# A change to a kernel

A Trainium2 kernel in raw Bass. Each change is traced through the code before it is run; then its result is given, and at the end why.

## The inputs

From the reference program:

~~~python
kernel_name = 'mk_metaformer_d2_conv_nhwc768_r4_8c67d3'
~~~

The reference program's inputs, by name, type and shape:

~~~text
x: float32 [1, 16, 16, 192]
L0_conv_w_qkv: float32 [192, 576]
L0_conv_b_qkv: float32 [576]
L0_conv_w_o: float32 [192, 192]
L0_conv_b_o: float32 [192]
L0_conv_rel_pos_h: float32 [31, 16]
L0_conv_rel_pos_w: float32 [31, 16]
L0_ffn_router_W: float32 [8, 192]
L0_ffn_gate_W_0: float32 [432, 192]
L0_ffn_gate_W_1: float32 [528, 192]
L0_ffn_gate_W_2: float32 [624, 192]
L0_ffn_gate_W_3: float32 [752, 192]
L0_ffn_gate_W_4: float32 [896, 192]
L0_ffn_gate_W_5: float32 [1088, 192]
L0_ffn_gate_W_6: float32 [1312, 192]
L0_ffn_gate_W_7: float32 [1584, 192]
L0_ffn_up_W_0: float32 [432, 192]
L0_ffn_up_W_1: float32 [528, 192]
L0_ffn_up_W_2: float32 [624, 192]
L0_ffn_up_W_3: float32 [752, 192]
L0_ffn_up_W_4: float32 [896, 192]
L0_ffn_up_W_5: float32 [1088, 192]
L0_ffn_up_W_6: float32 [1312, 192]
L0_ffn_up_W_7: float32 [1584, 192]
L0_ffn_down_W_0: float32 [192, 432]
L0_ffn_down_W_1: float32 [192, 528]
L0_ffn_down_W_2: float32 [192, 624]
L0_ffn_down_W_3: float32 [192, 752]
L0_ffn_down_W_4: float32 [192, 896]
L0_ffn_down_W_5: float32 [192, 1088]
L0_ffn_down_W_6: float32 [192, 1312]
L0_ffn_down_W_7: float32 [192, 1584]
L1_conv_qkv_w: float32 [576, 192]
L1_conv_qkv_b: float32 [576]
L1_conv_proj_w: float32 [192, 192]
L1_conv_proj_b: float32 [192]
L1_ffn_gate_w: float32 [8, 192]
L1_ffn_gate_b: float32 [8]
L1_ffn_w1: float32 [8, 768, 192]
L1_ffn_b1: float32 [8, 768]
L1_ffn_w2: float32 [8, 192, 768]
L1_ffn_b2: float32 [8, 192]
~~~

## The kernel

This version passes the check below. Parts that the changes do not touch are left out, as marked.

~~~python
from contextlib import ExitStack
import concourse.bass as bass
import numpy as np
from concourse import mybir
P = 128
F32 = mybir.dt.float32
F32R = mybir.dt.float32r
BF16 = mybir.dt.bfloat16
ALU = mybir.AluOpType
ACT = mybir.ActivationFunctionType
AX_X = mybir.AxisListType.X
TOK = 256
TT = TOK // P
GRID = 16
C = 192
# ... lines 16 to 19 left out
SLOT = 32
HB = P // SLOT
HG = HEADS // HB
# ... lines 23 to 26 left out
JOBS = 2 * TOK // SLOTS
# ... lines 28 to 32 left out
REL = 2 * GRID - 1
REL_W = GRID - 1 + P
E = 8
HID0 = [432, 528, 624, 752, 896, 1088, 1312, 1584]
HID1 = 4 * C
BANK = 512
TILES0 = [-(-h // P) for h in HID0]
SIZE0 = [3 * h + n * C for h, n in zip(HID0, TILES0)]
OFF0 = [sum(SIZE0[:e]) for e in range(E + 1)]
TILES1 = HID1 // P
SIZE1 = HID1 + HID1 // 2 + TILES1 * C
W_Q, W_K, W_V, W_OUT, W_ROUTER = 0, QK, 2 * QK, 2 * QK + C, 2 * QK + 2 * C
W_END = W_ROUTER + E
B_V, B_O, B_GATE = 0, C, 2 * C
B_END = B_GATE + E
C_QK = 3 * P + 4 + E
CONST_W = C_QK + 2 * 2 * HG
# ... lines 50 to 56 stand in the diff
    with ExitStack() as ctx:
        def sb(name, shape, dtype=F32):
            return ctx.enter_context(nc.sbuf_tensor(name, [P] + shape, dtype))
        def sem(name):
            return ctx.enter_context(nc.semaphore(name))
        w0 = sb("w0", [OFF0[E]])
        att = sb("att", [2, W_END])
        par = sb("par", [2, B_END])
# ... lines 65 to 69 left out
        bias_qk = const[:, C_QK:CONST_W].rearrange("p (l g) -> p l g", l=2)
# ... lines 71 to 88 left out
        used = [0]
        def carve(n):
            used[0] += n
            return scratch[:, used[0] - n:used[0]]
        qT = carve(HG * TOK).rearrange("p (g t) -> p g t", g=HG)
        v1 = sb("v1", [TT, HEADS, SLOT])
        neg_max = sb("neg_max", [HEADS, TT])
# ... lines 96 to 101 stand in the diff
                    for i in range(2))
        o_sum = sb("o_sum", [TT, HEADS])
        o_tok = sb("o_tok", [TT, C])
        oT = sb("oT", [2, TOK])
        used[0] = 0
        chosen = parts[:].rearrange("p a g t -> p (a g t)")[:, 0:TT * E * SLOTS].rearrange("p (t e s) -> p t e s", t=TT, e=E)
        xn_parts = parts[:].rearrange("p a g t -> p (a g t)")[:, TT * E * SLOTS:TT * E * SLOTS + 2 * TT * C]
# ... lines 109 to 116 left out
        fetched = carve(TT * 2 * C).rearrange("p (i c) -> p i c", i=TT * 2)
# ... lines 118 to 120 left out
        def carve_w0(*shape):
            n = int(np.prod(shape))
# ... lines 123 to 125 left out
        JOB_ROOMS = 2
# ... lines 127 to 144 left out
        job_regs = ctx.enter_context(nc.sbuf_tensor("job_regs", [1, 1 + JOBS], mybir.dt.int32))
        count = sb("count", [E])
        place = sb("place", [TT, E])
        over_place = sb("over_place", [TT])
        counts = ctx.enter_context(nc.sbuf_tensor("counts", [1, E + 1], mybir.dt.int32))
# ... lines 150 to 161 left out
        pick_gate = sb("pick_gate", [TT * 2])
# ... lines 163 to 167 left out
        bank = [ctx.enter_context(nc.psum_tensor(f"bank{i}", [P, BANK], F32)) for i in range(8)]
        x_landed, const_landed, par_landed, rel_landed = (sem(s) for s in ("x_landed", "const_landed", "par_landed", "rel_landed"))
        k_landed, q_landed, rest_landed, att_landed = (sem(s) for s in ("k_landed", "q_landed", "rest_landed", "att_landed"))
        e0_landed = [sem(f"e0_landed{i}") for i in range(E)]
        e1_landed = [sem(f"e1_landed{i}") for i in range(E)]
        bias_landed = sem("bias_landed")
        ones_set, zeros_set = sem("ones_set"), sem("zeros_set")
        vec_step = sem("vec_step")
# ... lines 176 to 181 stand in the diff
        scores_psum, max_ready, probs_ready = sem("scores_psum"), sem("max_ready"), sem("probs_ready")
        probsT_psum, probsT_vec, probsT_act = sem("probsT_psum"), sem("probsT_vec"), sem("probsT_act")
        o_copied, o_turned = sem("o_copied"), sem("o_turned")
        o_psum, o_ready, oT_psum, oT_ready = sem("o_psum"), sem("o_ready"), sem("oT_psum"), sem("oT_ready")
        proj_psum, x_added, x_ready = sem("proj_psum"), sem("x_added"), sem("x_ready")
        router_sum_psum, router_ready = sem("router_sum_psum"), sem("router_ready")
        top_ready, mean_ready = sem("top_ready"), sem("mean_ready")
        logit_psum, logit_ready, exp_ready = sem("logit_psum"), sem("logit_ready"), sem("exp_ready")
        gate_ready = sem("gate_ready")
        combT_psum, combT_ready, bias2_psum = sem("combT_psum"), sem("combT_ready"), sem("bias2_psum")
        acc_ready = sem("acc_ready")
        xn_rounded, xn_split = sem("xn_rounded"), sem("xn_split")
        picked, place_psum, place_ready, counts_ready = sem("picked"), sem("place_psum"), sem("place_ready"), sem("counts_ready")
        chosen_ready, weighted_ready = sem("chosen_ready"), sem("weighted_ready")
        xe_psum, xe_act, xe_vec = sem("xe_psum"), sem("xe_act"), sem("xe_vec")
        weightedT_psum, weightedT_act, weightedT_vec = sem("weightedT_psum"), sem("weightedT_act"), sem("weightedT_vec")
        moe_done = sem("moe_done")
        rows_landed = [sem(f"rows_landed{layer}") for layer in range(2)]
        fetched_landed = [sem(f"fetched_landed{layer}") for layer in range(2)]
        rows_ready = sem("rows_ready")
        redo_step, stats_redone, rstd_redone, xn_redone = (sem(s) for s in ("redo_step", "stats_redone", "rstd_redone", "xn_redone"))
        def stream_sems(name):
            return {s: sem(f"{s}_{name}") for s in
                    ("up_psum", "silu_ready", "hidden_vec", "hidden_act", "hidden_used", "y_ready", "combined")}
        main = [stream_sems(f"main{layer}") for layer in range(2)]
        over = [None] + [stream_sems(f"over{i}") for i in range(1, PASSES)]
        over_chosen, over_gathered, over_x = ([None] + [sem(f"{s}{i}") for i in range(1, PASSES)]
                                              for s in ("over_chosen", "over_gathered", "over_x"))
        zeros_job, jobs_ready, job_picked, job_gathered, job_x = (
            sem(s) for s in ("zeros_job", "jobs_ready", "job_picked", "job_gathered", "job_x"))
# ... lines 212 to 218 stand in the diff
                      for ss in steps_of_layer]
        main_steps = [range(first_step[layer][E]) for layer in range(2)]
        def hidden_by_act(layer, n):
            return layer == 1 and n % 2 == 1
        def hidden_counts(layer, n):
            act = n // 2 if layer == 1 else 0
            return n - act, act
        def wait_hidden(eng, layer, sems, n):
            vec, act = hidden_counts(layer, n + 1)
            if hidden_by_act(layer, n):
                eng.wait_ge(sems["hidden_act"], act)
            else:
                eng.wait_ge(sems["hidden_vec"], vec)
# ... lines 232 to 245 left out
        def largest_count(eng):
            eng.wait_ge(counts_ready, 1)
            return eng.value_load(counts[0:1, E:E + 1], min_val=0, max_val=TOK)
        def extra_passes(eng, most, body, skipped, i=1):
            for e in range(E):
                n = eng.value_load(counts[0:1, e:e + 1], min_val=0, max_val=TOK)
                with eng.If(n > i * SLOTS):
                    body(i, e)
                with eng.Else():
                    for s, k in skipped(i, e):
                        if k:
                            eng.drain().then_inc(s, k)
            if i + 1 < PASSES:
                with eng.If(most > (i + 1) * SLOTS):
                    extra_passes(eng, most, body, skipped, i + 1)
        def jobs(eng, body, otherwise):
            eng.wait_ge(jobs_ready, 1)
            number = eng.value_load(job_regs[0:1, 0:1], min_val=0, max_val=JOBS)
            def rest(k):
# ... lines 265 to 275 stand in the diff
        def bias1_of(e, u, t):
            at = u * STEPS1 + t
            return bias1[:, e * TILES1 + at:e * TILES1 + at + 1] if e < E else job_bias[:, e - E, at:at + 1]
        def steps_of(layer, e):
            return range(first_step[layer][e], first_step[layer][e + 1])
        def turned_by_act(n):
            return n % 3 == 2
        def wait_probsT(eng, n):
            if turned_by_act(n):
                eng.wait_ge(probsT_act, (n + 1) // 3)
            else:
                eng.wait_ge(probsT_vec, n + 1 - (n + 1) // 3)
        block = ctx.enter_context(nc.Block())
        @block.sync
        def _(sp):
# ... lines 291 to 315 left out
            def load_job(k):
# ... lines 317 to 321 left out
                at = job_weights_at[k % JOB_ROOMS]
                sp.dma_start(w0[:, at:at + SIZE1], experts1[:, bass.ds(expert, 1), :].rearrange("p e c -> p (e c)")).then_inc(job_landed[k], 16)
            store_rows(1, range(2))
            jobs(sp, load_job, lambda k: store_rows(1, range(2, DIRECT)) if k <= JOB_ROOMS else None)
            sp.wait_ge(x_ready, 4)
# ... lines 327 to 329 left out
        def _(pool):
# ... lines 331 to 339 left out
            for n in range(4):
# ... lines 341 to 361 left out
                else:
# ... lines 363 to 369 left out
                    for e in range(DIRECT, E):
                        for t in range(TT):
                            nc.gpsimd.tensor_scalar(weighted[:, t, e - DIRECT, :], places, place[:, t, e:e + 1], gate[:, t, e:e + 1],
                                                    ALU.is_equal, ALU.mult).then_inc(weighted_ready, 1)
                    if layer == 0:
                        pool.wait_ge(xn_ready, xn_count(1))
                        pool.wait_ge(xnT_psum, 2)
                        nc.gpsimd.tensor_tensor(acc, x[:], xn[:], ALU.add).then_inc(acc_ready, 1)
                    pool.wait_ge(rows_ready, layer + 1)
                    pool.wait_ge(rows_landed[layer], 16 * (DIRECT + 1))
                    for i in range(TT * 2):
                        nc.gpsimd.indirect_dma_start(fetched[:, i], None, memory_rows[layer],
                                                     bass.IndirectOffsetOnAxis(ap=row_index[:, i:i + 1], axis=0)).then_inc(fetched_landed[layer], 16)
        @block.scalar
        def _(act):
# ... lines 385 to 391 left out
            def copy_o(layer, g):
                act.wait_ge(o_psum, layer * HEADS + (g + 1) * HB)
                act.wait_ge(q_split, HG * (layer + 1))
                nc.scalar.copy(qT[:, g, :], bank[6 + g % 2][:, 0:TOK]).then_inc(o_copied, 1)
# ... lines 396 to 398 left out
            def stream(layer, sems, ns, main_layer=None):
                for n in ns:
# ... lines 401 to 406 left out
                    elif hidden_by_act(layer, n):
# ... lines 408 to 410 left out
                        for u in range(2):
                            ins = nc.scalar.activation(hidden[:, n % RING, u], up_bank(n)[:, u], ACT.Relu, bias=bias1_of(e, u, t))
# ... lines 413 to 417 left out
            for layer in range(2):
                norm_T(2 * layer)
                act.wait_ge(const_landed, 16)
                act.wait_ge(q_psum, layer + 1)
                order = [(g, which) for which in range(2) for g in range(HG)] if layer == 0 else [(g, which) for g in range(HG) for which in range(2)]
                for g, which in order:
                    part, done = ((qT, q_ready), (q_round, q_rounded))[which]
# ... lines 425 to 430 stand in the diff
                        nc.scalar.activation(rows, bank[5 + half][:, 0:HG * P].rearrange("p (r g c) -> p r g c", r=8, g=HG),
                                             ACT.Copy, scale=small[:, 1:2]).then_inc(rel_half, 1)
                for h in range(HEADS + 2):
                    if h < HEADS:
                        head = layer * HEADS + h
                        act.wait_ge(max_ready, head + 1)
                        if head >= HB:
# ... lines 438 to 442 left out
                        for t in range(TT):
                            nc.scalar.activation(probs[:, h % HB, t, :], bank[h % HB][:, t * TOK:(t + 1) * TOK], ACT.Exp,
                                                 bias=neg_max[:, h, t:t + 1]).then_inc(probs_ready, 1)
# ... lines 446 to 463 left out
                for t in range(TT):
                    nc.scalar.activation(xn[:, t, :], x[:, t, :], ACT.Identity, bias=minus_mean[:, t:t + 1],
                                         scale=rstd[:, t:t + 1]).then_inc(xn_ready, 1)
                act.wait_ge(top_ready, layer + 1)
                for t in range(TT):
                    nc.scalar.activation(ex[:, t], logit[:, t], ACT.Exp, bias=neg_top[:, t:t + 1],
# ... lines 470 to 473 left out
                for batch in range(2):
                    act.wait_ge(xe_psum, 4 * layer + 2 * batch + 1)
                    nc.scalar.copy(xe_hi[:, 4 * batch:4 * batch + 4], bank[2 * batch][:, 0:4 * SLOTS].rearrange("p (e s) -> p e s", e=4)).then_inc(xe_act, 1)
# ... lines 477 to 481 left out
                if layer == 0:
                    with act.If(most > SLOTS):
# ... lines 484 to 489 left out
        def _(dve):
            steps = [0]
            def step(ins):
                steps[0] += 1
                ins.then_inc(vec_step, 1)
                dve.wait_ge(vec_step, steps[0])
# ... lines 496 to 499 left out
            def norm(n):
# ... lines 501 to 511 left out
                nc.vector.tensor_scalar(var_eps[:], mean_var[:, :, 1], LN_EPS[n], None, ALU.add).then_inc(stats_ready, 1)
# ... lines 513 to 516 left out
                if n % 2 == 1:
                    nc.vector.scalar_tensor_tensor(minus_mean[:], mean_var[:, :, 0], -1.0, rstd[:], ALU.mult, ALU.mult).then_inc(mean_ready, 1)
                    dve.wait_ge(scores_psum, (n // 2 + 1) * HEADS)
                for t in range(TT):
                    ins = nc.vector.tensor_scalar((xn_hi if n % 2 == 1 else xn)[:, t, :], x[:, t, :], mean_var[:, t, 0:1], rstd[:, t:t + 1],
                                                  ALU.subtract, ALU.mult)
# ... lines 523 to 526 left out
            def redo_norm():
                for t in range(TT):
                    nc.vector.tensor_tensor(x[:, t, :], acc[:, t], bank[4][:, t * C:(t + 1) * C], ALU.add).then_inc(redo_step, 1)
# ... lines 530 to 536 left out
                nc.vector.tensor_scalar(var_eps[:], mean_var[:, :, 1], LN_EPS[2], None, ALU.add).then_inc(stats_redone, 1)
                dve.wait_ge(rstd_redone, 1)
                for t in range(TT):
                    nc.vector.tensor_scalar(xn[:, t, :], x[:, t, :], mean_var[:, t, 0:1], rstd[:, t:t + 1],
                                            ALU.subtract, ALU.mult).then_inc(xn_redone, 1)
            def attend(layer):
# ... lines 543 to 545 left out
                for g in range(HG):
                    for part, done in ((k_hi, k_rounded), (kT, k_ready)):
                        nc.vector.tensor_scalar(part[:, g, :], bank[g // 2][:, (g % 2) * TOK:(g % 2 + 1) * TOK],
                                                bias_qk[:, layer, HG + g:HG + g + 1], SCALE,
                                                ALU.add, ALU.mult).then_inc(done, 1)
                def add_v():
                    dve.wait_ge(v_psum, layer + 1)
                    dve.wait_ge(par_landed, 16)
                    for t in range(TT):
                        nc.vector.tensor_tensor(v1[:, t, :, 0:HD], bank[6][:, t * C:(t + 1) * C].rearrange("p (h d) -> p h d", d=HD),
                                                par[:, layer, B_V:B_V + C].rearrange("p (h d) -> p h d", d=HD), ALU.add).then_inc(v_ready, 1)
                for g in range(HG):
                    dve.wait_ge(q_ready, HG * layer + g + 1)
                    dve.wait_ge(q_rounded, HG * layer + g + 1)
                    nc.vector.scalar_tensor_tensor(q_parts[:, g], q_round[:, g].bitcast(F32), small[:, 3:4], qT[:, g],
                                                   ALU.mult, ALU.add).then_inc(q_split, 1)
                if layer == 0:
                    dve.wait_ge(rel_half, 2)
                    for half, b in enumerate((7, 3)):
                        dve.wait_ge(rel_psum, 3 + half)
                        for g in range(HG):
                            cols = relT[:, g, :].rearrange("p (r c) -> p c r", c=GRID)[:, 8 * half:8 * half + 8]
                            new = bank[b][:, 0:HG * P].rearrange("p (c g r) -> p c g r", c=8, g=HG)[:, :, g]
                            nc.vector.scalar_tensor_tensor(cols, new, small[:, 2:3], cols, ALU.mult, ALU.add).then_inc(rel_ready, 1)
# ... lines 570 to 572 left out
                for h in range(HEADS + 2):
                    if h < HEADS:
                        dve.wait_ge(scores_psum, layer * HEADS + h + 1)
                        nc.vector.tensor_reduce(neg_max[:, h, :], bank[h % HB][:].rearrange("p (t k) -> p t k", t=TT),
                                                AX_X, ALU.max, negate=True).then_inc(max_ready, 1)
# ... lines 578 to 588 left out
                def normalise(part, heads):
                    dve.wait_ge(o_turned, 2 * layer + part + 1)
                    n = heads.stop - heads.start
                    for t in range(TT):
                        o = bank[t][:, 0:QK].rearrange("p (h d) -> p h d", d=SLOT)[:, heads]
                        step(nc.vector.reciprocal(o_sum[:, t, heads], o[:, :, HD]))
                        nc.vector.tensor_tensor(o_tok[:, t, HD * heads.start:HD * heads.stop].rearrange("p (h d) -> p h d", d=HD), o[:, :, 0:HD],
                                                o_sum[:, t, heads].unsqueeze(2).to_broadcast([P, n, HD]), ALU.mult).then_inc(o_ready, 1)
                normalise(0, slice(0, 2 * HB))
                dve.wait_ge(router_sum_psum, layer + 1)
                nc.vector.scalar_tensor_tensor(router[0:CH], bank[5][0:CH, TT * E:(TT + 1) * E].unsqueeze(1).to_broadcast([CH, 2, E]), -1.0 / C,
                                               att[0:CH, :, W_ROUTER:W_ROUTER + E], ALU.mult, ALU.add).then_inc(router_ready, 1)
                normalise(1, slice(2 * HB, HEADS))
                for t in range(TT):
                    step(nc.vector.tensor_tensor(x[:, t, :], x[:, t, :], par[:, layer, B_O:B_O + C], ALU.add))
                dve.wait_ge(proj_psum, layer + 1)
                for t in range(TT):
                    nc.vector.tensor_tensor(x[:, t, :], x[:, t, :], bank[4][:, t * C:(t + 1) * C], ALU.add).then_inc(x_added, 1)
            def route(layer):
# ... lines 608 to 613 left out
                both(lambda t: nc.vector.scalar_tensor_tensor(logit[:, t], bank[5][:, t * E:(t + 1) * E], rstd[:, t:t + 1],
                                                              par[:, layer, B_GATE:B_GATE + E], ALU.mult, ALU.add))
# ... lines 616 to 618 left out
                step(nc.vector.tensor_tensor(hits[:], small[:, 4:4 + E].unsqueeze(1).unsqueeze(1).to_broadcast([P, TT, 2, E]),
                                             index8[:, :, 0:2].unsqueeze(3).to_broadcast([P, TT, 2, E]), ALU.is_equal))
                nc.vector.tensor_tensor(mask[:], hits[:, :, 0], hits[:, :, 1], ALU.add).then_inc(picked, 1)
                nc.vector.tensor_scalar(neg_top, top8[:, :, 0], -1.0, None, ALU.mult).then_inc(top_ready, 1)
# ... lines 623 to 627 left out
                nc.vector.scalar_tensor_tensor(place[:], bank[4][:, 0:TT * E].rearrange("p (t e) -> p t e", e=E), 1.0, mask[:],
                                               ALU.add, ALU.mult).then_inc(place_ready, 1)
                dve.wait_ge(place_ready, layer + 1)
            def weigh_gates(layer):
                dve.wait_ge(exp_ready, TT * (layer + 1))
                step(nc.vector.tensor_tensor(gate[:], ex[:], mask[:], ALU.mult))
                if layer == 1:
                    step(nc.vector.tensor_reduce(total, gate[:], AX_X, ALU.add))
                step(nc.vector.reciprocal(total, total))
                nc.vector.tensor_tensor(gate[:], gate[:], total.unsqueeze(2).to_broadcast([P, TT, E]), ALU.mult).then_inc(gate_ready, 1)
            def find_rows(layer):
                step(nc.vector.tensor_scalar(fits[:], place[:, :, 0:DIRECT], float(SLOTS), None, ALU.is_le))
                step(nc.vector.scalar_tensor_tensor(row_of[:], small[:, 4:4 + DIRECT].unsqueeze(1).to_broadcast([P, TT, DIRECT]), float(SLOTS),
                                                    place[:, :, 0:DIRECT], ALU.mult, ALU.add))
                step(nc.vector.scalar_tensor_tensor(row_of[:], row_of[:], -1.0 - ZERO_ROW, fits[:], ALU.add, ALU.mult))
                step(nc.vector.tensor_tensor(by_pick[:, :, :, 0:DIRECT], hits[:, :, :, 0:DIRECT],
                                             row_of[:].unsqueeze(2).to_broadcast([P, TT, 2, DIRECT]), ALU.mult))
                step(nc.vector.tensor_reduce(row_sum[:], by_pick[:, :, :, 0:DIRECT], AX_X, ALU.add))
                nc.vector.tensor_scalar(row_index[:].rearrange("p (t j) -> p t j", t=TT), row_sum[:], float(ZERO_ROW), None,
                                        ALU.add).then_inc(rows_ready, 1)
            def gate_picks():
                step(nc.vector.tensor_tensor(by_pick[:], hits[:], gate[:].unsqueeze(2).to_broadcast([P, TT, 2, E]), ALU.mult))
                step(nc.vector.tensor_reduce(pick_gate[:].rearrange("p (t j) -> p t j", t=TT), by_pick[:], AX_X, ALU.add))
            def add_fetched(layer, i):
                into = (acc, x[:])[layer][:, i // 2, :]
                if i == 0:
                    dve.wait_ge(fetched_landed[layer], 16 * TT * 2)
                    if layer == 0:
                        dve.wait_ge(acc_ready, 1)
                step(nc.vector.scalar_tensor_tensor(into, fetched[:, i], pick_gate[:, i:i + 1], into, ALU.mult, ALU.add))
            def copy_y(sems, e, main):
                if not main and e >= 2:
                    dve.wait_ge(sems["combined"], e - 1)
                nc.vector.tensor_copy(y_room(e, main), y_bank(e)[0:SLOTS, 0:C]).then_inc(sems["y_ready"], 1)
            def stream(layer, sems, ns, end):
                for n in ns:
                    e, t, m = steps_of_layer[layer][n]
                    if not hidden_by_act(layer, n):
                        dve.wait_ge(sems["silu_ready"] if layer == 0 else sems["up_psum"], n + 1)
                        if n >= RING:
                            dve.wait_ge(sems["hidden_used"], n - RING + 1)
                    if layer == 0:
                        nc.vector.tensor_tensor(hidden[0:m, n % RING, 0], silu_g[0:m, n % 2, :], up_bank(n)[0:m, 1], ALU.mult).then_inc(sems["hidden_vec"], 1)
                    elif not hidden_by_act(layer, n):
                        for u in range(2):
                            ins = nc.vector.tensor_scalar(hidden[:, n % RING, u], up_bank(n)[:, u], bias1_of(e, u, t), 0.0, ALU.add, ALU.max)
# ... lines 674 to 704 left out
            def list_jobs():
                for i in range(PASSES - 1):
                    step(nc.vector.scalar_tensor_tensor(keys[:, i], count[:], float((i + 1) * SLOTS), places[:, i * E:(i + 1) * E],
                                                        ALU.is_gt, ALU.mult))
                every = keys.rearrange("p a b -> p (a b)")
                for k in range(JOBS):
                    step(nc.vector.tensor_reduce(job_key[:, k:k + 1], every, AX_X, ALU.max))
                    step(nc.vector.scalar_tensor_tensor(every, every, job_key[:, k:k + 1], every, ALU.not_equal, ALU.mult))
            def number_jobs():
                step(nc.vector.tensor_scalar(job_base, job_key, float(E), None, ALU.is_gt))
                step(nc.vector.scalar_tensor_tensor(job_expert, job_base, -float(E), job_key, ALU.mult, ALU.add))
                step(nc.vector.tensor_scalar(job_base, job_base, 1.0, float(SLOTS), ALU.add, ALU.mult))
                step(nc.vector.tensor_tensor(job_is, places[:, 0:E].unsqueeze(1).to_broadcast([P, JOBS, E]),
                                             job_expert.unsqueeze(2).to_broadcast([P, JOBS, E]), ALU.is_equal))
                step(nc.vector.tensor_scalar(job_number[:, 1:1 + JOBS], job_key, 0.0, None, ALU.is_gt))
                step(nc.vector.tensor_reduce(job_number[:, 0:1], job_number[:, 1:1 + JOBS], AX_X, ALU.add))
                step(nc.vector.tensor_scalar(job_number[:, 1:1 + JOBS], job_expert, -1.0, 0.0, ALU.add, ALU.max))
                nc.vector.tensor_copy(job_regs[:], job_number[0:1, :]).then_inc(jobs_ready, 1)
            def place_jobs():
                for values, result in ((place, job_place), (gate, job_gate)):
                    product = job_tmp[:, 0:TT * JOBS * E].rearrange("p (t j e) -> p t j e", t=TT, j=JOBS)
                    step(nc.vector.tensor_tensor(product, job_is.unsqueeze(1).to_broadcast([P, TT, JOBS, E]),
                                                 values[:].unsqueeze(2).to_broadcast([P, TT, JOBS, E]), ALU.mult))
                    step(nc.vector.tensor_reduce(result, product, AX_X, ALU.add))
                step(nc.vector.tensor_tensor(job_place, job_place, job_base.unsqueeze(1).to_broadcast([P, TT, JOBS]), ALU.subtract))
                product = job_tmp.rearrange("p (j t e) -> p j t e", j=JOBS, t=TILES1)
                step(nc.vector.tensor_tensor(product, job_is.unsqueeze(2).to_broadcast([P, JOBS, TILES1, E]),
                                             bias1[:].rearrange("p (e t) -> p t e", e=E).unsqueeze(1).to_broadcast([P, JOBS, TILES1, E]), ALU.mult))
                step(nc.vector.tensor_reduce(job_bias, product, AX_X, ALU.add))
            def pick_job(k):
                for t in range(TT):
                    nc.vector.tensor_scalar(job_chosen[:, k, t], places, job_place[:, t, k:k + 1], None, ALU.is_equal).then_inc(job_picked, 1)
                    nc.vector.tensor_scalar(job_weighted[:, k, t], places, job_place[:, t, k:k + 1], job_gate[:, t, k:k + 1],
                                            ALU.is_equal, ALU.mult).then_inc(job_picked, 1)
# ... lines 739 to 750 left out
            def extra(i, e):
                done = over_chosen[i]
                nc.vector.tensor_scalar(over_place[:], place[:, :, e], -float(i * SLOTS), None, ALU.add).then_inc(done, 1)
                dve.wait_ge(done, OVER_CHOSEN * e + 1)
                for t in range(TT):
                    nc.vector.tensor_scalar(chosen[:, t, 0, :], places, over_place[:, t:t + 1], None, ALU.is_equal).then_inc(done, 1)
                    nc.vector.tensor_scalar(weighted[:, t, 0, :], places, over_place[:, t:t + 1], gate[:, t, e:e + 1],
                                            ALU.is_equal, ALU.mult).then_inc(done, 1)
# ... lines 759 to 764 left out
                return [(over_chosen[i], OVER_CHOSEN), (over_x[i], OVER_X), (over[i]["hidden_vec"], len(steps_of(0, e))),
                        (over[i]["y_ready"], 1)]
            def experts(layer):
                dve.wait_ge(scores_psum, (layer + 1) * HEADS)
                for batch in range(2):
                    some = slice(4 * batch, 4 * batch + 4)
                    for t in range(TT):
                        nc.vector.tensor_tensor(chosen[:, t, some], places.unsqueeze(1).to_broadcast([P, 4, SLOTS]),
# ... lines 773 to 787 stand in the diff
                        dve.wait_ge(bias_landed, 32)
                if layer == 0:
                    most = largest_count(dve)
                stream(layer, main[layer], main_steps[layer], "main")
                if layer == 0:
                    dve.wait_ge(main[0]["combined"], LATE)
                    dve.wait_ge(acc_ready, 1)
                    for t in range(TT):
                        nc.vector.tensor_tensor(x[:, t, :], acc[:, t], bank[4][:, t * C:(t + 1) * C], ALU.add).then_inc(moe_done, 1)
                    norm(2)
                    with dve.If(most > SLOTS):
                        extra_passes(dve, most, extra, skipped)
                        redo_norm()
                    with dve.Else():
                        dve.drain().then_inc(stats_redone, 1)
                else:
                    def job(k):
                        if k > 0:
                            pick_job(k)
                            copy_job(k)
                        stream(1, main[1], steps_of(1, E + k), "job" if k else "first job")
                    def finish_jobs(k):
                        if k == 0:
# ... lines 811 to 816 stand in the diff
            dve.wait_ge(const_landed, 16)
            attend(0)
            norm(1)
            route(0)
            experts(0)
            attend(1)
# ... lines 823 to 830 stand in the diff
                pe.wait_ge(ones_set, 3)
                for _ in range(n):
                    nc.tensor.matmul(bank[b][:, 0:P], ones[:], ones[:], start=True, stop=True)
            def norm_T(n):
                if n % 2 == 0:
                    pe.wait_ge(xn_ready, xn_count(n))
                if n == 2:
                    pe.wait_ge(moe_done, TT)
# ... lines 839 to 850 left out
            def project(out_ap, at):
                for half in range(2):
                    last = nc.tensor.matmul(out_ap, att[0:CH, half, at:at + P], xnT[0:CH, half, :], start=half == 0, stop=half == 1)
# ... lines 854 to 883 left out
            def turn(layer, h):
# ... lines 885 to 888 left out
                for k in range(TT):
                    for t in range(TT):
                        at = k * TOK + t * P
                        last = nc.tensor.transpose(bank[4 + head % 2][:, at:at + P], probs[:, h % HB, t, k * P:(k + 1) * P], ident)
# ... lines 893 to 908 left out
            def attend(layer):
# ... lines 910 to 917 left out
                        last = project(bank[2 + g // 2][:, (g % 2) * TOK:(g % 2 + 1) * TOK], W_Q + g * P)
                    last.then_inc(q_psum, 1)
                if layer == 0:
                    pe.wait_ge(q_landed, 16)
                    project_q()
                    pe.wait_ge(k_landed, 16)
                    project_k()
# ... lines 925 to 932 stand in the diff
                            window = rel_t[:, axis, GRID - 1 - i:GRID - 1 - i + P]
                            at = (i % 8) * HG * GRID
                            wide = 1 if i + 1 == GRID else 2
                            last = nc.tensor.matmul(bank[banks[i // 8]][:, at:at + wide * HG * GRID], window, lines[:, i:i + wide],
                                                    start=True, stop=True)
                            if i % 8 == 7:
                                last.then_inc(rel_psum, 1)
# ... lines 940 to 949 left out
                keep_clock(KEEP_SCORES[layer], 1)
# ... lines 951 to 956 left out
                keep_clock(KEEP_FIRST, 5)
# ... lines 958 to 964 left out
                for t in range(TT):
                    for g in range(2):
                        last = nc.tensor.transpose(bank[t][:, g * P:(g + 1) * P], qT[:, g, t * P:(t + 1) * P], ident)
# ... lines 968 to 978 left out
                for t in range(TT):
                    last = nc.tensor.transpose(bank[t][:, 2 * P:3 * P], qT[:, 2, t * P:(t + 1) * P], ident)
# ... lines 981 to 991 left out
                    last = nc.tensor.matmul(bank[4][:, t * C:(t + 1) * C], oT[0:CH, 1, t * P:(t + 1) * P], att[0:CH, 1, W_OUT:W_OUT + C],
                                            start=False, stop=True, skip_group_check=True)
                last.then_inc(proj_psum, 1)
            def route(layer):
                pe.wait_ge(router_ready, layer + 1)
                for t in range(TT):
                    for half in range(2):
# ... lines 999 to 1005 stand in the diff
                both = mask[:].rearrange("p t e -> p (t e)")
                nc.tensor.matmul(bank[4][:, 0:TT * E], upper_b[:], both, start=True, stop=False, skip_group_check=True)
                nc.tensor.matmul(bank[4][:, E:2 * E], ones_b[:], mask[:, 0], start=False, stop=True, skip_group_check=True)
                for t in range(TT):
# ... lines 1010 to 1016 stand in the diff
                        if ready is not None and i == 0:
                            pe.wait_ge(chosen_ready, ready + t + 1)
                        last = nc.tensor.matmul(out_ap, part[:, t, c * CL:c * CL + P], tokens(t),
                                                start=i == 0 and t == 0, stop=i == 1 and t == TT - 1)
                return last
            def first_products(layer, n, tokens, begin):
# ... lines 1023 to 1029 stand in the diff
                nc.tensor.matmul(tile[:, 0], w0[:, begin + long[0]:begin + long[0] + m], hi, start=True, stop=False,
                                 skip_group_check=True)
                nc.tensor.matmul(tile.rearrange("p u s -> p (u s)"), w0[:, begin + short:begin + short + m],
                                 lo.rearrange("p u s -> p (u s)"), start=False, stop=False, skip_group_check=True)
                return nc.tensor.matmul(tile[:, 1], w0[:, begin + long[1]:begin + long[1] + m], hi, start=False, stop=True,
                                        skip_group_check=True)
            def down(layer, sems, n, begin):
# ... lines 1037 to 1040 left out
                for u in range(layer + 1):
                    at = 3 * HID0[e] + t * C if layer == 0 else HID1 + HID1 // 2 + (t + u * STEPS1) * C
                    ins = nc.tensor.matmul(y_bank(e)[0:SLOTS, 0:C], hidden[0:m, n % RING, u], w0[0:m, begin + at:begin + at + C],
# ... lines 1044 to 1051 left out
            def turn_weighted(layer):
                pe.wait_ge(weighted_ready, TT * LATE * (layer + 1))
                for e in range(LATE):
                    for t in range(TT):
                        at = e * TOK + t * P
                        last = nc.tensor.transpose(bank[7][0:SLOTS, at:at + P], weighted[:, t, e, :], ident)
                last.then_inc(weightedT_psum, 1)
            def experts(layer):
                for batch in range(2):
                    pe.wait_ge(xn_rounded, TT * (layer + 1))
                    pe.wait_ge(xn_split, layer + 1)
                    for c in range(2):
                        gather(bank[2 * batch + c][:, 0:4 * SLOTS], c, lambda t: chosen[:, t, 4 * batch:4 * batch + 4].rearrange("p e s -> p (e s)"),
                               TT * (2 * layer + batch)).then_inc(xe_psum, 1)
# ... lines 1066 to 1073 left out
                for n in main_steps[layer]:
# ... lines 1075 to 1084 left out
                    if n == lag:
                        pe.wait_ge(place_ready, layer + 1)
                        pe.wait_ge(counts_ready, layer + 1)
# ... lines 1088 to 1094 left out
                    if n >= lag:
                        down(layer, sems, n - lag, begin[steps_of_layer[layer][n - lag][0]])
# ... lines 1097 to 1106 left out
                for n in main_steps[layer][-lag:]:
                    down(layer, sems, n, begin[E - 1])
                if layer == 0:
                    combine(0, sems, E - 1, weightedT[:, LATE - 1], False, True)
                    with pe.If(most < SLOTS + 1):
                        keep_clock(KEEP_NORM)
                        second_layer()
                    with pe.Else():
# ... lines 1115 to 1119 left out
            def extra(i, e):
# ... lines 1121 to 1129 left out
                for n in ns:
# ... lines 1131 to 1133 left out
                    if n - LAG[0] in ns:
                        down(0, sems, n - LAG[0], OFF0[e])
                for n in ns[-LAG[0]:]:
                    down(0, sems, n, OFF0[e])
# ... lines 1138 to 1152 left out
            def job(k):
# ... lines 1154 to 1159 left out
                for n in ns:
                    wait_hidden(pe, 1, sems, n - DEPTH)
                    first_products(1, n, tokens_of(E + k), begin).then_inc(sems["up_psum"], 1)
                    if n - LAG[1] in ns:
                        down(1, sems, n - LAG[1], begin)
                combine_last(E + k - 1)
                for n in ns[-LAG[1]:]:
                    down(1, sems, n, begin)
# ... lines 1168 to 1174 left out
            keep_clock(KEEP_START)
# ... lines 1176 to 1182 left out
def lay_out(inputs):
    f = {k: np.asarray(v) for k, v in inputs.items()}
    def heads_apart(w):
        w = w.reshape(w.shape[0], HEADS, 1, HD)
        return np.concatenate([w, w], axis=2).reshape(w.shape[0], QK)
    def layer_weights(qkv, w_out, router):
        q, k, v = qkv[:, 0:C], qkv[:, C:2 * C], qkv[:, 2 * C:3 * C]
        both = np.concatenate([heads_apart(q), heads_apart(k), v, w_out, router], axis=1)
        return both.reshape(2, CH, W_END).transpose(1, 0, 2)
    def layer_params(b_qkv, b_out, b_gate):
        rows = np.concatenate([b_qkv[2 * C:3 * C], b_out, b_gate])
        return np.broadcast_to(rows, (P, rows.size))
    def apart_bias(b_qkv):
        return heads_apart(b_qkv[None, 0:2 * C].reshape(2, C)).reshape(2 * HG, P).T
    w = np.stack([
        layer_weights(f["L0_conv_w_qkv"], f["L0_conv_w_o"], f["L0_ffn_router_W"].T),
        layer_weights(f["L1_conv_qkv_w"].T, f["L1_conv_proj_w"].T, f["L1_ffn_gate_w"].T)])
    no_bias = np.zeros((E,), np.float32)
    params = np.stack([layer_params(f["L0_conv_b_qkv"], f["L0_conv_b_o"], no_bias),
                       layer_params(f["L1_conv_qkv_b"], f["L1_conv_proj_b"], f["L1_ffn_gate_b"])], axis=1)
    rel = np.zeros((HB, SLOT, 2, REL_W), np.float32)
    for axis, name in enumerate(("L0_conv_rel_pos_h", "L0_conv_rel_pos_w")):
        for b in range(HB):
            at = SLOT * b + GRID * axis
            rel[b, 0:HD, axis, at:at + REL] = f[name][::-1].T
    key = np.arange(TOK)
    slot = np.arange(P) % SLOT
    onehot = np.where(slot[:, None] < GRID, key // GRID == slot[:, None], key % GRID == slot[:, None] - GRID)
    ranks = np.broadcast_to(np.arange(E), (P, E))
    masks = np.stack([slot < GRID, slot >= GRID, -1.0 * (slot >= GRID)], axis=1)
    numbers = np.arange(P)
    const = np.concatenate([np.eye(P), numbers[:, None] < numbers, np.broadcast_to(numbers + 1, (P, P)),
                            np.full((P, 1), -0.5), masks, ranks, apart_bias(f["L0_conv_b_qkv"]), apart_bias(f["L1_conv_qkv_b"]),
                            onehot], axis=1).astype(np.float32)
# ... lines 1217 to 1223 stand in the diff
    lo = w1[P:C].reshape(CL, E, 2, HID1 // 2).transpose(2, 0, 1, 3).reshape(P, E, HID1 // 2)
    w2 = f["L1_ffn_w2"].transpose(0, 2, 1).reshape(E, TILES1, P, C).transpose(2, 0, 1, 3).reshape(P, E, TILES1 * C)
    experts1 = np.concatenate([w1[0:P], lo, w2], axis=2)
    arrays = {
        "x": f["x"].reshape(TOK, C), "weights": w, "params": params,
        "rel": rel.reshape(P, 2, REL_W), "const": const, "experts0": experts0, "experts1": experts1,
        "bias1": f["L1_ffn_b1"].reshape(E * TILES1, P).T, "bias2": f["L1_ffn_b2"],
    }
    return {k: np.ascontiguousarray(v, dtype=np.float32) for k, v in arrays.items()}
def kernel(**inputs):
# ... lines 1234 to 1241 left out
    return result.results[0]["out_dram"].reshape(1, GRID, GRID, C)
~~~

## The check

Each version is built for the chip and then run in the instruction-level simulator with its race detector on. The run must end, and the outputs must be finite and agree with the reference within bounds. A version can fail by a data race, a semaphore race, a deadlock, NaN or inf, wrong values, a read of memory that it has not written, or a refusal by the build. The simulator fills memory that was never written with NaN and refuses most reads of bytes that still belong to an earlier tile. The race detector takes semaphore waits and drains, with what follows from them, as order. Queue order serves between TensorE's matmuls and transposes, except in the row-tile case below; on another engine it does not order a compute instruction's write after an earlier compute instruction's read, whatever the distance. It also counts as data races, when nothing orders them, two engines on one PSUM bank and 32-partition quadrant, reads included; two matmuls from different row tiles of one tiling mode into one bank and quadrant; and two Pool instructions in which different Q7 cores both read or both write the same 16 partitions, the cores being counted from each operand's start partition. A wait on an engine's compute instruction covers its earlier compute instructions. Most reads of SBUF or PSUM bytes last written under another tensor's name are refused, padding included.

## Change 1, to the kernel above

~~~diff
--- before.py
+++ after.py
@@ -50,7 +50,7 @@
 DIRECT = 6
 ZERO_ROW = DIRECT * SLOTS
 SCRATCH = HG * TOK * 3 + (HB + TRING - 3) * TT * TOK
-KEEP_START, KEEP_SCORES, KEEP_FIRST, KEEP_ROUTE, KEEP_PLACE, KEEP_NORM = 12, (2, 7), 4, 6, 5, 16
+KEEP_START, KEEP_SCORES, KEEP_FIRST, KEEP_ROUTE, KEEP_PLACE, KEEP_NORM = 10, (2, 7), 4, (6, 3), (4, 2), 16
 LN_EPS = [1e-6, 1e-5, 1e-6, 1e-5]
 def metaformer_kernel(nc, x_in, weights, params, rel_in, const_in, experts0, experts1,
                       bias1_in, bias2_in, out):
@@ -96,6 +96,7 @@
         probs_room = carve(HB * TT * TOK)
         probs = probs_room.rearrange("p (h t k) -> p h t k", h=HB, t=TT)
         onehot = probs_room[:, 0:TOK]
+        q_cols = probs_room[:, TOK:TOK + HG * TOK].rearrange("p (g c r) -> p g c r", g=HG, c=GRID)
         probsT_room = carve(TRING * TT * TOK)
         probsT = probsT_room.rearrange("p (h k t) -> p h k t", h=TRING, k=TT)
         kT, relT = (probsT_room[:, (i + TRING - 4) * HG * TOK:(i + TRING - 3) * HG * TOK].rearrange("p (g t) -> p g t", g=HG)
@@ -176,6 +177,7 @@
         stats_ready, rstd_ready, xn_ready = sem("stats_ready"), sem("rstd_ready"), sem("xn_ready")
         xnT_psum, xnT_act, xnT_vec = sem("xnT_psum"), sem("xnT_act"), sem("xnT_vec")
         q_psum, k_psum, v_psum, rel_psum = sem("q_psum"), sem("k_psum"), sem("v_psum"), sem("rel_psum")
+        q_turned = sem("q_turned")
         q_ready, q_rounded, q_split = sem("q_ready"), sem("q_rounded"), sem("q_split")
         k_ready, k_rounded, k_split, v_ready = sem("k_ready"), sem("k_rounded"), sem("k_split"), sem("v_ready")
         rel_half, rel_ready, rel_rounded, rel_split = sem("rel_half"), sem("rel_ready"), sem("rel_rounded"), sem("rel_split")
@@ -212,7 +214,7 @@
         job_landed = [sem(f"job_landed{k}") for k in range(JOBS)]
         out_landed = sem("out_landed")
         STEPS1 = TILES1 // 2
-        steps0 = [(e, t, min(P, HID0[e] - t * P)) for e in range(E) for t in range(TILES0[e])]
+        steps0 = [(e, t, P) for e in range(E) for t in range(TILES0[e])]
         steps1 = [(e, t, P) for e in range(E + JOBS) for t in range(STEPS1)]
         steps_of_layer = (steps0, steps1)
         first_step = [[next(n for n, step in enumerate(ss) if step[0] == e) for e in range(ss[-1][0] + 1)] + [len(ss)]
@@ -265,11 +267,11 @@
                 if k == JOBS:
                     otherwise(k)
                     return
-                with eng.If(number > k):
+                with eng.If(number < k + 1):
+                    otherwise(k)
+                with eng.Else():
                     body(k)
                     rest(k + 1)
-                with eng.Else():
-                    otherwise(k)
             rest(0)
         def tokens_of(e):
             return (xe_hi[:, e], xe_lo[:, e]) if e < E else (job_xe_hi[:, e - E], job_xe_lo[:, e - E])
@@ -425,6 +427,9 @@
                     nc.scalar.activation(part[:, g, :], bank[2 + g // 2][:, (g % 2) * TOK:(g % 2 + 1) * TOK], ACT.Identity,
                                          bias=bias_qk[:, layer, g:g + 1]).then_inc(done, 1)
                 if layer == 0:
+                    for g in range(HG):
+                        columns = bank[2 + g // 2][:, (g % 2) * TOK:(g % 2 + 1) * TOK].rearrange("p (r c) -> p c r", c=GRID)
+                        nc.scalar.activation(q_cols[:, g], columns, ACT.Identity, bias=bias_qk[:, layer, g:g + 1]).then_inc(q_turned, 1)
                     for half in range(2):
                         act.wait_ge(rel_psum, half + 1)
                         rows = relT[:].rearrange("p g (r c) -> p r g c", c=GRID)[:, 8 * half:8 * half + 8]
@@ -773,15 +778,16 @@
                                                 place[:, t, some].unsqueeze(2).to_broadcast([P, 4, SLOTS]), ALU.is_equal).then_inc(chosen_ready, 1)
                     if batch == 0:
                         weigh_gates(layer)
-                step(nc.vector.tensor_copy(count[:], bank[4][:, TT * E:(TT + 1) * E]))
-                step(nc.vector.tensor_copy(counts[0:1, 0:E], count[0:1, :]))
-                nc.vector.tensor_reduce(counts[0:1, E:E + 1], count[0:1, :], AX_X, ALU.max).then_inc(counts_ready, 1)
                 for batch in range(2):
                     dve.wait_ge(xe_psum, 4 * layer + 2 * batch + 2)
                     for half in range(2):
                         rows = slice(CL * half, CL * (half + 1))
                         nc.vector.tensor_copy(xe_lo[rows, 4 * batch:4 * batch + 4, half, :],
                                               bank[2 * batch + 1][CL:P, 0:4 * SLOTS].rearrange("p (e s) -> p e s", e=4)).then_inc(xe_vec, 1)
+                    if batch == 0:
+                        step(nc.vector.tensor_copy(count[:], bank[4][:, TT * E:(TT + 1) * E]))
+                        step(nc.vector.tensor_copy(counts[0:1, 0:E], count[0:1, :]))
+                        nc.vector.tensor_reduce(counts[0:1, E:E + 1], count[0:1, :], AX_X, ALU.max).then_inc(counts_ready, 1)
                     if layer == 1 and batch == 0:
                         dve.wait_ge(combT_psum, 1)
                         nc.vector.tensor_copy(combT[0:E, :], bank[5][0:E, P:P + TOK]).then_inc(combT_ready, 1)
@@ -811,6 +817,8 @@
                             for i in range(2 * TT):
                                 add_fetched(1, i)
                         dve.wait_ge(main[1]["combined"], LATE + k)
+                        for t in range(TT):
+                            nc.vector.tensor_tensor(x[:, t, :], x[:, t, :], bank[4][:, t * C:(t + 1) * C], ALU.add).then_inc(x_ready, 2)
                     jobs(dve, job, finish_jobs)
             dve.wait_ge(x_landed, 16)
             norm(0)
@@ -823,8 +831,6 @@
             norm(3)
             route(1)
             experts(1)
-            for t in range(TT):
-                nc.vector.tensor_tensor(x[:, t, :], x[:, t, :], bank[4][:, t * C:(t + 1) * C], ALU.add).then_inc(x_ready, 2)
         @block.tensor
         def _(pe):
             def keep_clock(n, b=3):
@@ -925,8 +931,9 @@
                     pe.wait_ge(rel_landed, 32)
                     pe.wait_ge(q_ready, HG)
                     for axis, banks in enumerate(((5, 6), (7, 3))):
-                        order = "p g (r c) -> p r g c" if axis == 0 else "p g (r c) -> p c g r"
-                        lines = qT[:].rearrange(order, c=GRID)
+                        lines = qT[:].rearrange("p g (r c) -> p r g c", c=GRID) if axis == 0 else q_cols.rearrange("p g c r -> p c g r")
+                        if axis == 1:
+                            pe.wait_ge(q_turned, HG)
                         for i in range(GRID):
                             if (axis, i) == (1, GRID // 2):
                                 pe.wait_ge(q_rounded, HG)
@@ -999,7 +1006,7 @@
                         last = nc.tensor.matmul(bank[5][:, t * E:(t + 1) * E], xnT[0:CH, half, t * P:(t + 1) * P], router[0:CH, half],
                                                 start=half == 0, stop=half == 1)
                 last.then_inc(logit_psum, 1)
-                keep_clock(KEEP_ROUTE)
+                keep_clock(KEEP_ROUTE[layer])
             def places_of(layer):
                 pe.wait_ge(picked, layer + 1)
                 pe.wait_ge(ones_set, 6)
@@ -1010,7 +1017,7 @@
                     last = nc.tensor.matmul(bank[4][:, 2 * E:3 * E], ones_b[:], mask[:, t], start=False, stop=t == TT - 1,
                                             skip_group_check=True)
                 last.then_inc(place_psum, 1)
-                keep_clock(KEEP_PLACE)
+                keep_clock(KEEP_PLACE[layer])
             def gather(out_ap, c, tokens, ready=None):
                 for i, part in enumerate((xn_hi, xn_lo)):
                     for t in range(TT):
@@ -1023,7 +1030,8 @@
                 e, t, m = steps_of_layer[layer][n]
                 hi, lo = tokens
                 if layer == 0:
-                    long, short = (t * P, HID0[e] + t * P), 2 * HID0[e] + t * P
+                    at = min(t * P, HID0[e] - P)
+                    long, short = (at, HID0[e] + at), 2 * HID0[e] + at
                 else:
                     long, short = (t * P, (STEPS1 + t) * P), HID1 + t * P
                 tile = up_bank(n)[0:m]
@@ -1217,7 +1225,8 @@
     blocks = []
     for e in range(E):
         gate, up, down = f[f"L0_ffn_gate_W_{e}"].T, f[f"L0_ffn_up_W_{e}"].T, f[f"L0_ffn_down_W_{e}"].T
-        down = np.pad(down, ((0, TILES0[e] * P - HID0[e]), (0, 0))).reshape(TILES0[e], P, C)
+        whole = (TILES0[e] - 1) * P
+        down = np.concatenate([down[0:whole], np.zeros((TILES0[e] * P - HID0[e], C)), down[whole:]]).reshape(TILES0[e], P, C)
         blocks += [gate[0:P], up[0:P], np.concatenate([gate[P:C], up[P:C]]), down.transpose(1, 0, 2).reshape(P, -1)]
     experts0 = np.concatenate(blocks, axis=1)
     w1 = f["L1_ffn_w1"].transpose(2, 0, 1)
~~~

### Trace

1. Hunks in order:
   - KEEP_START becomes 10, and KEEP_ROUTE and KEEP_PLACE become tuples.
   - `q_cols` is a new view of `probs_room`.
   - The semaphore `q_turned` is new.
   - `steps0` has m = P everywhere.
   - `jobs` swaps its If and Else arms.
   - ACT makes three new copies from banks 2 and 3.
   - `count`/`counts` are computed after the first batch's wait on `xe_psum`.
   - The last additions to `x` move into `finish_jobs`.
   - PE axis 1 reads `q_cols`.
   - `keep_clock` is indexed by layer at two calls.
   - `first_products` uses a clamped start.
   - The down weights are padded before the tail.

2. Constants. HB = 4; three groups are used (`qT[:, 2, ...]`), so HG = 3 and HEADS = 12. Both `route(layer)` and `places_of(layer)` have `layer` in scope, so the tuples index to ints. One more semaphore brings the listed total to about 146 of the 256 on the core, of which some are reserved.

3. Extent of `q_cols`. `probs_room` holds 4·2·256 = 2048 columns and `q_cols` takes 256..1023. `onehot` is 0..255, `kT` and `relT` lie in `probsT_room`, and `qT` is an earlier carve. The carves sum to 768 + 2048 + 512·TRING, which equals SCRATCH, so no new space is taken. The bytes are part of `scratch`, the same tensor name for writer and reader.

4. Contents. ACT writes `q_cols[:, g]`, shape [P, 16, 16], from columns rearranged to (c, r). PE's `lines` is then "p c g r", the same index meaning as the old view of `qT`. `lines[:, i:i+2]` has 2·3·16 = 96 columns; at i = 7 the start is 336 and the end 432, within 512; i = 15 takes wide = 1. ACT may read PSUM in fp32 and write SBUF, so the operand is legal. The bias and function match the `qT` write.

5. Is `q_cols` read before it is written? ACT raises `q_turned` once for each g, to 3; PE runs `pe.wait_ge(q_turned, HG)` at axis 1 before its first matmul. Later, `probs` overwrites the bytes at h = 0 and 1. ACT first passes `max_ready`, which DVE raises after `scores_psum`, which PE raises after all the rel matmuls. That chain orders the overwrite.

6. Could PE write bank 2 or 3 while ACT still makes the new copies? Rel axis 0 uses banks 5 and 6; axis 1 uses 7 and then 3, both after the `q_turned` wait. Score matmuls into bank 2 come later in PE order. DVE's k evacuation reads banks 0 and 1. A cycle is not formed either: ACT makes the copies before `act.wait_ge(rel_psum, half + 1)`, and they need only q and the bias.

7. Overlapped tiles. For e = 0, HID0 = 432 with 4 tiles: t = 0 gives at = 0, t = 2 gives 256, t = 3 gives min(384, 304) = 304. Rows 304..431 are computed; the first 80 repeat the previous tile's. Down has `whole` = 384, then 512 − 432 = 80 zero rows, then the 48 real rows, so partition 80 pairs with hidden 384. For 528, t = 4 starts at 400, with 112 zeros and 16 real rows. For 1584, 13 tiles, at = 1456, 80 zeros, then 48. The duplicates are finite and multiply zero.

8. Shapes with m = P: `hidden[0:m]`, `silu_g[0:m]` and `up_bank(n)[0:m]` are full tiles, as every other step already used. The tile count is unchanged, so semaphore counts stay. `lay_out` casts to float32 at the end, so the float64 zeros do no harm.

9. Moved counts. DVE now waits for `xe_psum` 4·layer + 2 first, which PE raises after the batch 0 gather, needing only `chosen`, `xn_hi` and `xn_lo`. PE asks for `counts_ready` at n == lag, after the gathers. Can PE overwrite bank 4 earlier? The printed wait `pe.wait_ge(counts_ready, layer + 1)` still stands ahead of the combines at and after lag; gathers use banks 0 to 3, `turn_weighted` 7. `combT_ready` still follows the counts in DVE order, so the bias product cannot pass them. Readers go through `eng.wait_ge(counts_ready, 1)`, and both steps keep their waits.

10. Final additions. `finish_jobs` runs once on each path: at the first k with number < k + 1, or at k == JOBS. It waits for `combined` LATE + k, then adds bank 4 to `x`, 2 + 2 = 4 on `x_ready`, which is what SP awaits. The preceding writes of `x` by `add_fetched` are steps with waits.

11. Does the swapped trace order matter? `number < k + 1` is the exact complement of `number > k`. But `step` keeps a Python counter: `steps[0] += 1`, then `dve.wait_ge(vec_step, steps[0])`. `finish_jobs(0)` makes four steps. It was traced after `body(0)` and now is traced before it. Let S be the count on entry. With no job, the waits are now S+1..S+4, exactly what is raised.

12. With at least one job, the skipped arm has already advanced the counter by four. A step inside `body(0)` would wait for S+5 while only S+1 arrives, and would hang. `add_fetched` on the "first job" path is the likely such step, but the tail of `stream` is left out, so this is not shown.

13. Which path does the check take? `job_key > E` needs only one subtraction, so PASSES − 1 = 2, which suggests SLOTS near 96 against a mean of 64 picks per expert. Overflow is not the expected case, and the counts depend on the drawn inputs. On the no-job path the new trace order gives right counts whatever the hidden body does.

14. Weighing. Race, content, padding and cycle checks close. The riskiest new access is PE's read of `q_cols`, closed by `pe.wait_ge(q_turned, HG)`. The remaining danger is the step counter if layer 1 overflows, a hang. The printed lines do not show that path taken, so a pass is the more likely result.

Verdict before the run: it passes the check (chance of passing: 73 in 100).

### Result

The version deadlocked.

~~~text
DeadlockException: Deadlock detected!
simulate(): machine quiescent with 16 timeline(s) still parked — deadlock:
  Core 0: DVE waits for an instruction of its own.
  The program has branches, so an instruction said to be still to come may never run.
  Core 0: DVE is stuck at I-3096 (TensorScalarPtr, kernel.py:662): vec_step (Sem127) is 96 and must be >= 100. DVE I-3096 (TensorScalarPtr, kernel.py:662) would add 1, but DVE is stuck at it; 2 more instructions would add to it.
  Core 0: PL is stuck at I-6774 (EventSemaphore, just after kernel.py:383): barrier_Pool_Activation_PE_DVE_SP_gather (Sem96) is 1 and must be >= 4. SP I-6771 (Drain, just after kernel.py:329) would add 1, but comes 2 instructions after I-236, where SP is stuck; 2 more instructions would add to it.
  Core 0: ACT is stuck at I-6766 (EventSemaphore, just after kernel.py:414): barrier_Pool_Activation_PE_DVE_SP_release (Sem97) is 0 and must be >= 1. PL I-6775 (EventSemaphore) would add 4, but comes 1 instruction 
~~~

## Trying a fix

Step 12 found this fault: `vec_step` 96 against 100 is its S+1 against S+5, with S = 95, at DVE I-3096 in `add_fetched`. The swapped arms of `jobs` set it off. Each arm must start from S; restoring `steps[0]` in `finish_jobs` serves both paths.

~~~diff
--- before.py
+++ after.py
@@ -815,6 +815,8 @@
                     def finish_jobs(k):
                         if k == 0:
+                            before = steps[0]
                             for i in range(2 * TT):
                                 add_fetched(1, i)
+                            steps[0] = before
                         dve.wait_ge(main[1]["combined"], LATE + k)
                         for t in range(TT):
~~~

Tracing `finish_jobs(0)` now leaves the counter at S, so either arm waits for S+1 to S+4, which it raises itself. No printed DVE step follows `jobs`, so no later count depends on the path. The job path then reaches the moved additions, whose two increments of 2 give `x_ready` its 4. A slip in left-out job code or wrong values hidden by the hang remain possible; a pass is likely. Chance of passing: 86 in 100.

The patched version passed the check.

The pass confirms the repair on the path with jobs; the path without jobs follows from the code alone, and the patched version was not run on a chip. The patch cures the fault: the build emits waits for counts that the running arm raises. It gives up no part of the change and adds no instruction. That the "first job" stream makes the same four additions is likely, its lines being left out.

## Why change 1 failed

A wait on a semaphore has to ask for a count that the instructions run on the path taken can raise. `step` takes its number from Python while both arms are traced, so the arm traced second inherits the increments of the first. Before the change `body(0)` was traced first, and that order alone kept the surplus off the arm with jobs.

The rule comes from the code. A chip would hang too (not run there): the Trainium skill's page on debugging hangs lists unsatisfiable semaphore waits as a cause.

The trace in hindsight. Step 12 found the mechanism; step 13 dropped it with "Overflow is not the expected case", argued from a mean of 64 picks, which sets no upper bound on the largest expert's count.

The passing kernel settled the path. It traced `body(0)` first, so its `finish_jobs(0)` came after any steps of that arm. With four additions there, a run without jobs would have waited for S+5 with only S+1 raised, and that kernel would have hung. It passed, so at least one job ran.

Step 12 rightly called `add_fetched` on the first job's path likely, and printed lines support it: for k > 0 `finish_jobs` skips `add_fetched`, layer 1's fetched rows still have to be added, and `stream(1, main[1], steps_of(1, E + k), "job" if k else "first job")` singles out the first job. Step 14's "do not show that path taken" missed that, with those likely additions, the old kernel's pass points to the path with jobs; its forecast rested on this and on step 13. Step 11's arithmetic for the path without jobs was right.

To carry over. When a change reorders the arms of a runtime branch, recount every semaphore value taken from a Python counter that either arm advances. Where the old order would hang on one path, the old kernel's pass shows which path the test takes.
